# A change to a kernel

A Trainium2 kernel in raw Bass. Each change is traced through the code before it is run; then its result is given, and at the end why.

## The inputs

From the reference program:

~~~python
kernel_name = 'mk_adaln_d1_jaxref_r8_1e1e9a'
~~~

The reference program's inputs, by name, type and shape:

~~~text
L0_attn_x: float32 [8, 256, 128]
L0_attn_wq: float32 [128, 128]
L0_attn_bq: float32 [128]
L0_attn_wk: float32 [128, 128]
L0_attn_bk: float32 [128]
L0_attn_wv: float32 [128, 128]
L0_attn_bv: float32 [128]
L0_attn_wo: float32 [128, 128]
L0_attn_bo: float32 [128]
L0_ffn_Wqkv: float32 [6, 128, 3072]
L0_ffn_q_scale: float32 [6, 64]
L0_ffn_k_scale: float32 [6, 64]
L0_ffn_Wo: float32 [6, 1024, 128]
L0_ffn_ln_g: float32 [6, 128]
L0_ffn_ln_b: float32 [6, 128]
L0_ffn_W1: float32 [6, 128, 682]
L0_ffn_b1: float32 [6, 682]
L0_ffn_W2: float32 [6, 341, 128]
L0_ffn_b2: float32 [6, 128]
L0_c: float32 [8, 128]
L0_wmod: float32 [128, 768]
~~~

## The kernel

This version passes the check below. Parts that the changes do not touch are left out, as marked.

~~~python
import concourse.bass as bass
from concourse import mybir
from contextlib import ExitStack
BATCH, TOKENS, DIM = 8, 256, 128
COLS = BATCH * TOKENS
TILES = TOKENS // 128
HEADS = 16
LAYERS = 6
DH = 64
PAIRS = HEADS // 2
WINDOW = 32
WINDOWS = TOKENS // WINDOW
INNER = HEADS * DH
FF = int(DIM * 4 * 2 / 3)
FFC = 3
FFP = [128, 128, FF - 256]
WA = 6 * INNER + 4
WF = 2 * FF + FFC * DIM + 2 * FFC + 3
QK_SCALE = 8.0
LN_EPS = 1e-5
def adaln_kernel(nc, xT, cT, wmod, w_att1, v_att1, w_att, w_ffn, c_f32, c_bf16, out):
    f32 = mybir.dt.float32
    bf16 = mybir.dt.bfloat16
    ALU = mybir.AluOpType
    ACT = mybir.ActivationFunctionType
    X = mybir.AxisListType.X
    ds = bass.ds
    ctx = ExitStack()
    with ctx:
        def sb(name, shape, dt=f32):
            return ctx.enter_context(nc.sbuf_tensor(name, shape, dt))
        def sem(name):
            return ctx.enter_context(nc.semaphore(name))
        consts = sb("consts", [128, c_f32.shape[1]])
        at = [0]
# ... lines 36 to 51 left out
        ident_b = cb[:, 0:128]
        mask_b = [cb[:, 128 + 64 * t:192 + 64 * t] for t in range(TILES)]
        wa = sb("wa", [128, WA])
        wq, wq_r, wk, wk_r = [wa[:, INNER * j:INNER * (j + 1)].rearrange("p (c n) -> p c n", c=PAIRS)
                              for j in range(4)]
        wv = wa[:, 4 * INNER:5 * INNER].rearrange("p (v n) -> p v n", v=2)
        wo = wa[:, 5 * INNER:6 * INNER].rearrange("p (c n) -> p c n", c=PAIRS)
        qk_vec = wa[:, 6 * INNER:WA]
        wf = sb("wf", [128, WF])
        w1 = wf[:, 0:2 * FF]
        w2 = wf[:, 2 * FF:2 * FF + FFC * DIM].rearrange("p (c n) -> p c n", c=FFC)
# ... lines 63 to 96 left out
        c1.at = after_ln
# ... lines 98 to 118 left out
        c2 = Carve()
        c2.at = 0
        qk_tab = c2(4, TOKENS)
        PAD = WINDOW + TOKENS
        xs = [c2(PAD) for _ in range(2)]
        t_cos = [c2(2, TOKENS) for _ in range(2)]
        t_sin = [c2(2, TOKENS) for _ in range(2)]
        ln_at = c2.at
        sq = c2(2 * PAIRS, TOKENS)
        k0 = c2(PAIRS, TOKENS)
        nrm, nrm_c, rinv = c2(TOKENS), c2(TOKENS), c2(TOKENS)
        rq = [c2(TILES, 2, PAIRS) for _ in range(2)]
        qr = [c2(PAIRS, TOKENS) for _ in range(2)]
        kr = [c2(PAIRS, PAD) for _ in range(2)]
        vw_at = c2.at
        vw = [c2(WINDOWS, 512) for _ in range(2)]
        pr = [c2(HEADS, 2 * WINDOW) for _ in range(TILES)]
        mx, rs, rsi = [[c2(HEADS) for _ in range(TILES)] for _ in range(3)]
        pt = [c2(PAIRS, 128) for _ in range(TILES)]
        ow = [c2(PAIRS, 128) for _ in range(TILES)]
        ot = c2(PAIRS, TOKENS)
        c3 = Carve()
        c3.at = vw_at
        gl = [c3(512) for _ in range(FFC)]
        hh = [c3(512) for _ in range(FFC)]
        c4 = Carve()
        c4.at = ln_at
        f_c, f_q, f_s = c4(COLS), c4(COLS), c4(COLS)
        f_sd, f_rs = c4(16), c4(16)
        PS = [ctx.enter_context(nc.psum_tensor(f"ps{i}", [128, 512], f32)) for i in range(8)]
        pb, sbk, tb, ob = PS[0:2], PS[2:4], PS[4:6], PS[6:8]
        wb = PS[0:2] + PS[6:8]
        VB = (0, 1, 2, 3, 1, 2, 1, 2)
        S = {}
        def sems(*names):
            for n in names:
                S[n] = sem(n)
        sems("in_x", "in_mod", "in_const", "in_w1", "wa_in", "wf_in", "stored")
        sems("silu_e", "silu_done", "mod_mm", "mod_step", "mod_done")
        sems("mean_mm", "cent", "cent_sq", "var_mm", "sd_done", "rstd_done", "rstd_mm", "normed", "affine", "h_in")
        sems("a_qk", "a_qksb", "a_sq", "a_n2", "a_qa", "a_ka", "a_km", "a_sc", "a_cl", "a_sqrt", "a_vmm", "a_vs",
             "b_exp", "b_ri", "b_rw", "b_t", "b_pd", "b_pa", "b_pv", "b_r", "b_o", "b_on", "b_y", "b_tmp", "b_x")
        sems("pads", "tab", "xs_in", "qk_mm", "t_done", "sq_done", "add_done", "nrm_mm", "nrm_sd", "nrm_max", "rinv_done",
             "rq_mm", "rq_done", "kb_mm", "k_done", "v_mm", "v_done",
             "s_mm", "sc_done", "mx_done", "sub_done", "exp_done", "rs_sum", "rs_done", "tr_mm", "tr_out",
             "pv_mm", "o_done", "y_mm", "x_done")
        sems("fs_in", "h_mm", "gl_done", "hh_done", "y2_mm", "xf_done")
        block = ctx.enter_context(nc.Block())
        def batch(t, b):
            return t[:, ds(b * TOKENS, TOKENS)]
        def rep(ap, dim, n):
            ap = ap.unsqueeze(dim)
            shape = list(ap.shape)
            shape[dim] = n
            return ap.broadcast_to(shape)
        class Bank:
            def enter(self, last):
                self.last = last
            def take(self, pe, name, value):
                if self.last:
                    pe.wait_ge(S[self.last[0]], self.last[1])
                self.last = (name, value)
# ... lines 181 to 203 left out
        def ln_dve(dve, k, src, bc, bsd, brs):
            for n in range(4):
                dve.wait_ge(S["mean_mm"], 4 * k + n + 1)
                c = slice(512 * n, 512 * n + 512)
                dve.tensor_tensor(bc[:, c], src[:, c], pb[n % 2][:, :], ALU.subtract).then_inc(S["cent"], 1)
            dve.wait_ge(S["sd_done"], k + 1)
            dve.reciprocal(brs, bsd).then_inc(S["rstd_done"], 1)
            for n in range(4):
                dve.wait_ge(S["rstd_mm"], 4 * k + n + 1)
                c = slice(512 * n, 512 * n + 512)
                dve.tensor_tensor(bc[:, c], bc[:, c], pb[n % 2][:, :], ALU.mult).then_inc(S["normed"], 1)
# ... lines 215 to 226 left out
        LN_BUFS = dict(bc=ln_c, bq=ln_q, bsd=ln_sd, brs=ln_rs)
        LN_F = dict(bc=f_c, bq=f_q, bsd=f_sd, brs=f_rs)
        @block.sync
        def _(sp):
# ... lines 231 to 235 left out
            sp.dma_start(arena[:, after_ln:after_ln + 2560], w_att1).then_inc(S["in_w1"], 16)
            sp.dma_start(vec1, v_att1).then_inc(S["in_w1"], 16)
            sp.dma_start(wa[:, :], w_att[0, :, :]).then_inc(S["wa_in"], 16)
            sp.dma_start(wf[:, :], w_ffn[0, :, :]).then_inc(S["wf_in"], 16)
            with sp.Fori(0, LAYERS - 1) as l:
                sp.wait_ge(S["y_mm"], 8 * l + 8)
                sp.dma_start(wa[:, :], w_att[ds(l + 1, 1), :, :].rearrange("a p n -> (a p) n")).then_inc(S["wa_in"], 16)
                sp.wait_ge(S["xf_done"], 4 * l + 4)
                sp.dma_start(wf[:, :], w_ffn[ds(l + 1, 1), :, :].rearrange("a p n -> (a p) n")).then_inc(S["wf_in"], 16)
            sp.wait_ge(S["b_x"], 2 * BATCH + BATCH)
            sp.dma_start(out, xo[:, :]).then_inc(S["stored"], 16)
            sp.wait_ge(S["stored"], 16)
        @block.tensor
        def _(pe):
# ... lines 250 to 333 left out
            def dist_unit(UA, sa, UB, sb_):
                A, B = UA is not None, UB is not None
# ... lines 336 to 366 left out
            ln_pe(pe, 1, xo, ready1, ln_c, ln_q, ln_rs)
            banks = [Bank() for _ in wb]
            def qk(U, j):
                w = ((wq, wq_r), (wk, wk_r))[j // 4]
                for r in range(2):
                    n = 2 * (j % 2) + r
                    banks[n].take(pe, *(("sq_done", 8 * U + j + 1), ("t_done", 16 * U + 2 * j + 2))[r])
                    for c in range(2):
                        i = pe.matmul(wb[n][:, TOKENS * c:TOKENS * c + TOKENS], w[r][:, 2 * (j % 4) + c, :],
                                      xs[cur["sa"]][:, WINDOW:PAD], start=True, stop=True)
                    i.then_inc(S["qk_mm"], 1)
            def values(U, w):
                r = VB[w]
                banks[r].take(pe, "v_done", 8 * U + w + 1)
                for v in range(2):
                    i = pe.matmul(wb[r][64 * v:64 * v + 64, :], xs[cur["sa"]][:, WINDOW * w:WINDOW * w + 64],
                                  wv[:, v, :], start=True, stop=True)
                i.then_inc(S["v_mm"], 1)
            def norms(U):
                pe.wait_ge(S["sq_done"], 8 * U + 8)
                banks[0].take(pe, "nrm_sd", U + 1)
                for c in range(4):
                    for g in range(4):
                        i = pe.matmul(pb[0][32 * g:32 * g + 32, 0:TOKENS], slide[:, 30 - 2 * c:62 - 2 * c],
                                      sq[:, 4 * g + c, :], start=(c == 0), stop=(c == 3), skip_group_check=True)
                i.then_inc(S["nrm_mm"], 1)
            def q_norms(U):
                pe.wait_ge(S["rinv_done"], U + 1)
                for t in range(TILES):
                    i = pe.transpose(tb[0][:, 128 * t:128 * t + 128], rinv[:, 128 * t:128 * t + 128], ident)
                i.then_inc(S["rq_mm"], 1)
            def k_norms(U, j):
                banks[j].take(pe, "k_done", 4 * U + j + 1)
                for c in range(2):
                    i = pe.matmul(wb[j][:, TOKENS * c:TOKENS * c + TOKENS], k_sel[:, 2 * j + c, :], rinv,
                                  start=True, stop=True)
                i.then_inc(S["kb_mm"], 1)
            def scores(U, t, slot):
                if t == 0:
                    pe.wait_ge(S["add_done"], 8 * U + 8)
                    pe.wait_ge(S["k_done"], 4 * U + 4)
                    pe.wait_ge(S["rq_done"], U + 1)
                    pe.wait_ge(S["v_done"], 8 * U + 8)
                if not isinstance(U, int) or 4 * U + 2 * t > 0:
                    pe.wait_ge(S["sc_done"], 4 * U + 2 * t)
                for v in range(2):
                    pe.matmul(sbk[v][:, :], ident_b, rep(mask_b[t], 1, PAIRS), start=True, stop=False,
                              skip_group_check=True)
                for c in range(PAIRS):
                    for w in range(4):
                        W = 4 * t + w
                        for v in range(2):
                            p = slice(64 * v, 64 * v + 64)
                            i = pe.matmul(sbk[v][32 * w:32 * w + 32, 64 * c:64 * c + 64],
                                          qr[slot][p, c, 32 * W:32 * W + 32], kr[slot][p, c, 32 * W:32 * W + 64],
                                          start=False, stop=(c == PAIRS - 1), skip_group_check=True)
                i.then_inc(S["s_mm"], 1)
# ... lines 424 to 430 left out
            def p_t(U, t):
                pe.wait_ge(S["exp_done"], 2 * U + t + 1)
                if t == 0:
                    pe.wait_ge(S["rq_done"], U + 1)
                transposes(U, t, (0, 1)[t], pr[t].rearrange("p (c v) j -> p c (v j)", v=2))
            def o_t(U, t):
                pe.wait_ge(S["o_done"], 4 * U + 2 * t + 2)
                transposes(U, t, (2, 3)[t], ow[t])
            def pv(U, t, slot):
                for c in range(PAIRS):
                    for w in range(4):
                        for v in range(2):
                            p = slice(64 * v, 64 * v + 64)
                            i = pe.matmul(sbk[v][32 * w:32 * w + 32, 64 * c:64 * c + 64],
                                          pt[t][p, c, 32 * w:32 * w + 32],
                                          vw[slot][p, 4 * t + w, 64 * c:64 * c + 64], start=True, stop=True,
                                          skip_group_check=True)
                i.then_inc(S["pv_mm"], 1)
# ... lines 449 to 452 left out
                    i = pe.matmul(wb[3][:, 0:TOKENS], wo[:, c, :], ot[:, c, :], start=(c == 0), stop=(c == PAIRS - 1))
                i.then_inc(S["y_mm"], 1)
            cur = {}
            def win_unit(UA, sa, UB, sb_):
                A, B = UA is not None, UB is not None
                cur["sa"] = sa
                ua = UA if A else UB + 1
                for n in range(4):
                    banks[n].enter(("k_done", 4 * ua - 3 + n) if B else None)
                if A:
                    pe.wait_ge(S["xs_in"], 2 * UA + 2)
                    values(UA, 0)
                    values(UA, 1)
                if B:
                    scores(UB, 0, sb_)
                if A:
                    values(UA, 2)
                    values(UA, 3)
                if B:
                    scores(UB, 1, sb_)
                if A:
                    qk(UA, 0)
                    qk(UA, 1)
                if B:
                    p_t(UB, 0)
                if A:
                    qk(UA, 2)
                    qk(UA, 3)
                if B:
                    p_t(UB, 1)
                    pv(UB, 0, sb_)
                if A:
                    qk(UA, 4)
                    qk(UA, 5)
                if B:
                    o_t(UB, 0)
                    pv(UB, 1, sb_)
                if A:
                    qk(UA, 6)
                    qk(UA, 7)
                if B:
                    o_t(UB, 1)
                if A:
                    norms(UA)
                    for w in range(4, 8):
                        values(UA, w)
                if B:
                    out_proj(UB)
                if A:
                    if B:
                        pe.wait_ge(S["tr_out"], 8 * UB + 8)
                    q_norms(UA)
                    for j in range(4):
                        k_norms(UA, j)
            with pe.Fori(0, LAYERS) as l:
                pe.wait_ge(S["wa_in"], 16 * l + 16)
                win_unit(8 * l, 0, None, None)
                with pe.Fori(0, 3) as i2:
                    U = 8 * l + 2 * i2
                    win_unit(U + 1, 1, U, 0)
                    win_unit(U + 2, 0, U + 1, 1)
                win_unit(8 * l + 7, 1, 8 * l + 6, 0)
                win_unit(None, None, 8 * l + 7, 1)
                def ready2(pe):
                    pe.wait_ge(S["fs_in"], 3 * l + 3)
                ln_pe(pe, l + 2, f_s, ready2, f_c, f_q, f_rs)
# ... lines 519 to 544 left out
        def _(dve):
# ... lines 546 to 640 left out
            def dist_unit(UA, sa, UB, sb_):
                A, B = UA is not None, UB is not None
# ... lines 643 to 673 left out
            dist_unit(None, None, 7, 1)
            dve.wait_ge(S["b_x"], 2 * BATCH)
            ln_dve(dve, 1, xo, ln_c, ln_sd, ln_rs)
            def rotary(U, j, prologue):
                for r, dst in enumerate((t_cos, t_sin)):
                    dve.wait_ge(S["qk_mm"], 16 * U + 2 * j + r + 1)
                    if r == 0 and not (prologue and j < 2):
                        dve.wait_ge(S["add_done"], 8 * U + j - 1)
                    ins = nc.vector.tensor_tensor(dst[j % 2], wb[2 * (j % 2) + r][:, :].rearrange("p (c t) -> p c t", c=2),
                                                  rep(qk_tab[:, 2 * (j // 4) + r, :], 1, 2), ALU.mult)
                    ins.then_inc(S["t_done"], 1)
            def norm_inv(U):
                dve.wait_ge(S["nrm_sd"], U + 1)
                nc.vector.tensor_scalar(nrm_c, nrm, 1e-12, None, ALU.max).then_inc(S["nrm_max"], 1)
                dve.wait_ge(S["nrm_max"], U + 1)
                nc.vector.reciprocal(rinv, nrm_c).then_inc(S["rinv_done"], 1)
            def q_inv(U, slot):
                dve.wait_ge(S["rq_mm"], U + 1)
                nc.vector.tensor_scalar(rq[slot], tb[0][:, 0:256].rearrange("p (t g n) -> p t g n", t=2, g=4)[:, :, 0:2, 0:8],
                                        QK_SCALE, None, ALU.mult).then_inc(S["rq_done"], 1)
            def k_scale(U, j, slot):
                dve.wait_ge(S["kb_mm"], 4 * U + j + 1)
                dve.wait_ge(S["add_done"], 8 * U + 5 + j)
                nc.vector.tensor_tensor(kr[slot][:, 2 * j:2 * j + 2, WINDOW:PAD], k0[:, 2 * j:2 * j + 2, :],
                                        wb[j][:, :].rearrange("p (c t) -> p c t", c=2), ALU.mult)\
                    .then_inc(S["k_done"], 1)
            def scale_max(U, t, slot):
                dve.wait_ge(S["s_mm"], 2 * U + t + 1)
                p = pr[t].rearrange("p (c v) j -> p c v j", v=2)
                q = rq[slot].rearrange("p t g n -> p t (g n)")[:, t, :].rearrange("p (c v) -> p c v", v=2)
                for v in range(2):
                    nc.vector.tensor_tensor(p[:, :, v, :], sbk[v][:, :].rearrange("p (c j) -> p c j", c=PAIRS),
                                            rep(q[:, :, v], 2, 2 * WINDOW), ALU.mult).then_inc(S["sc_done"], 1)
                dve.wait_ge(S["sc_done"], 4 * U + 2 * t + 2)
                nc.vector.tensor_reduce(mx[t], pr[t], X, ALU.max).then_inc(S["mx_done"], 1)
            def row_sums(U, t):
                dve.wait_ge(S["exp_done"], 2 * U + t + 1)
                nc.vector.tensor_reduce(rs[t], pr[t], X, ALU.add).then_inc(S["rs_sum"], 1)
                dve.wait_ge(S["rs_sum"], 2 * U + t + 1)
                nc.vector.reciprocal(rsi[t], rs[t]).then_inc(S["rs_done"], 1)
            def o_norm(U, t):
                dve.wait_ge(S["pv_mm"], 2 * U + t + 1)
                dve.wait_ge(S["rs_done"], 2 * U + t + 1)
                o4 = ow[t].rearrange("p c (v n) -> p c v n", v=2)
                r3 = rsi[t].rearrange("p (c v) -> p c v", v=2)
                for v in range(2):
                    nc.vector.tensor_tensor(o4[:, :, v, :], sbk[v][:, :].rearrange("p (c n) -> p c n", c=PAIRS),
                                            rep(r3[:, :, v], 2, DH), ALU.mult).then_inc(S["o_done"], 1)
            def residual(U, b):
                dve.wait_ge(S["y_mm"], U + 1)
                nc.vector.tensor_tensor(batch(xi, b), wb[3][:, 0:TOKENS], batch(xi, b), ALU.add).then_inc(S["x_done"], 1)
            def win_unit(UA, sa, UB, sb_, b):
                A, B = UA is not None, UB is not None
                pro = not B
                if B:
                    scale_max(UB, 0, sb_)
                    scale_max(UB, 1, sb_)
                if A:
                    rotary(UA, 0, pro)
                    rotary(UA, 1, pro)
                if B:
                    row_sums(UB, 0)
                if A:
                    rotary(UA, 2, pro)
                    rotary(UA, 3, pro)
                if B:
                    row_sums(UB, 1)
                    o_norm(UB, 0)
                if A:
                    rotary(UA, 4, pro)
                    rotary(UA, 5, pro)
                if B:
                    o_norm(UB, 1)
                if A:
                    rotary(UA, 6, pro)
                    rotary(UA, 7, pro)
                    norm_inv(UA)
                if B:
                    residual(UB, b)
                if A:
                    q_inv(UA, sa)
                    if not pro:
                        dve.wait_ge(S["s_mm"], 2 * UA - 2)
                    for j in range(4):
                        k_scale(UA, j, sa)
            with dve.Fori(0, LAYERS) as l:
                dve.wait_ge(S["tab"], 4 * l + 4)
                win_unit(8 * l, 0, None, None, None)
                with dve.Fori(0, 3) as i2:
                    U = 8 * l + 2 * i2
                    win_unit(U + 1, 1, U, 0, 2 * i2)
                    win_unit(U + 2, 0, U + 1, 1, 2 * i2 + 1)
                win_unit(8 * l + 7, 1, 8 * l + 6, 0, 6)
                win_unit(None, None, 8 * l + 7, 1, 7)
                dve.wait_ge(S["fs_in"], 3 * l + 3)
                ln_dve(dve, l + 2, f_s, f_c, f_sd, f_rs)
                dve.wait_ge(S["wf_in"], 16 * l + 16)
# ... lines 771 to 792 left out
        def _(act):
# ... lines 794 to 834 left out
            def dist_unit(UA, sa, UB, sb_):
                A, B = UA is not None, UB is not None
# ... lines 837 to 863 left out
            ln_act(act, 1, ln_c, ln_q, ln_sd, xi, lambda b: mod[:, 4, b:b + 1], lambda b: mod[:, 3, b:b + 1])
            def shift_in(U, b, slot, prologue):
                if not prologue:
                    act.wait_ge(S["v_mm"], 8 * U - 8)
                nc.scalar.activation(xs[slot][0:64, WINDOW:PAD], xi[0:64, ds(b * TOKENS, TOKENS)], ACT.Copy)\
                    .then_inc(S["xs_in"], 1)
                nc.scalar.activation(xs[slot][64:128, WINDOW + 1:PAD], xi[64:128, ds(b * TOKENS, TOKENS - 1)], ACT.Copy)\
                    .then_inc(S["xs_in"], 1)
            def v_out(U, w, slot, prologue):
                act.wait_ge(S["v_mm"], 8 * U + w + 1)
                if w == 0 and not prologue:
                    act.wait_ge(S["pv_mm"], 2 * U - 2)
                nc.scalar.activation(vw[slot][:, w, :], wb[VB[w]][:, :], ACT.Copy).then_inc(S["v_done"], 1)
            def squares(U, j, prologue):
                act.wait_ge(S["t_done"], 16 * U + 2 * j + 1)
                if j == 0 and not prologue:
                    act.wait_ge(S["nrm_mm"], U)
                nc.scalar.activation(sq[:, 2 * j:2 * j + 2, :], wb[2 * (j % 2)][:, :].rearrange("p (c t) -> p c t", c=2), ACT.Square)\
                    .then_inc(S["sq_done"], 1)
            def norm_sqrt(U):
                act.wait_ge(S["nrm_mm"], U + 1)
                act.wait_ge(S["nrm_max"], U)
                nc.scalar.activation(nrm, pb[0][:, 0:TOKENS], ACT.Sqrt).then_inc(S["nrm_sd"], 1)
            def exps(U, t):
                act.wait_ge(S["sub_done"], 2 * U + t + 1)
                nc.scalar.activation(pr[t], pr[t], ACT.Exp).then_inc(S["exp_done"], 1)
            def tr_out(U, t, step, dst):
                for r in range(2):
                    act.wait_ge(S["tr_mm"], 8 * U + 2 * step + r + 1)
                    nc.scalar.activation(dst[:, 4 * r:4 * r + 4, :], tb[r][:, :].rearrange("p (c t) -> p c t", c=4),
                                         ACT.Copy).then_inc(S["tr_out"], 1)
            def p_out(U, t):
                tr_out(U, t, t, pt[t])
            def o_out(U, t):
                if t == 0:
                    act.wait_ge(S["y_mm"], U)
                tr_out(U, t, 2 + t, ot[:, :, 128 * t:128 * t + 128])
            def win_unit(UA, sa, UB, sb_, b):
                A, B = UA is not None, UB is not None
                pro = not B
                if A:
                    shift_in(UA, b, sa, pro)
                    for w in range(4):
                        v_out(UA, w, sa, pro)
                if B:
                    exps(UB, 0)
                if A:
                    squares(UA, 0, pro)
                    squares(UA, 1, pro)
                if B:
                    exps(UB, 1)
                    p_out(UB, 0)
                if A:
                    squares(UA, 2, pro)
                    squares(UA, 3, pro)
                if B:
                    p_out(UB, 1)
                if A:
                    squares(UA, 4, pro)
                    squares(UA, 5, pro)
                if B:
                    o_out(UB, 0)
                if A:
                    squares(UA, 6, pro)
                    squares(UA, 7, pro)
                if B:
                    o_out(UB, 1)
                if A:
                    norm_sqrt(UA)
                    v_out(UA, 4, sa, pro)
                    v_out(UA, 5, sa, pro)
                    v_out(UA, 6, sa, pro)
                    v_out(UA, 7, sa, pro)
            act.wait_ge(S["affine"], 16)
            act.wait_ge(S["pads"], 4)
            with act.Fori(0, LAYERS) as l:
                act.wait_ge(S["xf_done"], 4 * l)
                win_unit(8 * l, 0, None, None, 0)
                with act.Fori(0, 3) as i2:
                    U = 8 * l + 2 * i2
                    win_unit(U + 1, 1, U, 0, 2 * i2 + 1)
                    win_unit(U + 2, 0, U + 1, 1, 2 * i2 + 2)
                win_unit(8 * l + 7, 1, 8 * l + 6, 0, 7)
                win_unit(None, None, 8 * l + 7, 1, None)
                act.wait_ge(S["x_done"], 8 * l + 8)
                s3 = f_s.rearrange("p (b t) -> p b t", b=BATCH)
                x3 = xi[:, :].rearrange("p (b t) -> p b t", b=BATCH)
# ... lines 951 to 964 left out
        def _(pool):
# ... lines 966 to 976 left out
            for s in range(2):
                nc.gpsimd.memset(xs[s][:, 0:WINDOW + 1], 0.0).then_inc(S["pads"], 1)
                nc.gpsimd.memset(kr[s][:, :, 0:WINDOW], 0.0).then_inc(S["pads"], 1)
            def add(U, j, slot, prologue):
                pool.wait_ge(S["t_done"], 16 * U + 2 * j + 2)
                if j == 0 and not prologue:
                    pool.wait_ge(S["s_mm"], 2 * U - 2)
                    pool.wait_ge(S["k_done"], 4 * U)
                dst = qr[slot][:, 2 * j:2 * j + 2, :] if j < 4 else k0[:, 2 * (j - 4):2 * (j - 4) + 2, :]
                nc.gpsimd.tensor_tensor(dst, t_cos[j % 2], t_sin[j % 2], ALU.add).then_inc(S["add_done"], 1)
            def sub(U, t):
                pool.wait_ge(S["mx_done"], 2 * U + t + 1)
                nc.gpsimd.tensor_tensor(pr[t], pr[t], rep(mx[t], 2, 2 * WINDOW), ALU.subtract)\
                    .then_inc(S["sub_done"], 1)
            def win_unit(UA, sa, UB):
                A, B = UA is not None, UB is not None
                if B:
                    sub(UB, 0)
                    sub(UB, 1)
                if A:
                    for j in range(8):
                        add(UA, j, sa, not B)
            with pool.Fori(0, LAYERS) as l:
                pool.wait_ge(S["wa_in"], 16 * l + 16)
                pool.wait_ge(S["affine"], 8 * l + 16)
                for j in range(4):
# ... lines 1003 to 1005 left out
                with pool.Fori(0, 3) as i2:
                    U = 8 * l + 2 * i2
# ... lines 1008 to 1016 left out
    same = (p[:, None] // 32 == p[None, :] // 32) & (p[:, None] % 32 < 8)
# ... lines 1018 to 1043 left out
    seen = np.where(j < WINDOW, i <= j, j - WINDOW <= i)
# ... lines 1045 to 1047 left out
def kernel(**inputs):
# ... lines 1049 to 1065 left out
    swap = (np.arange(DH) + DH // 2) % DH
    qkv = g["L0_ffn_Wqkv"].reshape(LAYERS, DIM, 3, HEADS, DH)
    q, k, v = qkv[:, :, 0], qkv[:, :, 1], qkv[:, :, 2]
    two = lambda s: np.concatenate([s, s], 1)[:, :, None]
    qs, ks = g["L0_ffn_q_scale"], g["L0_ffn_k_scale"]
    w_att = np.concatenate(
        [m.reshape(LAYERS, DIM, INNER) for m in (q, q[..., swap], k, k[..., swap])]
        + [v.reshape(LAYERS, DIM, PAIRS, 2, DH).transpose(0, 1, 3, 2, 4).reshape(LAYERS, DIM, INNER),
           g["L0_ffn_Wo"].reshape(LAYERS, PAIRS, 128, DIM).transpose(0, 2, 1, 3).reshape(LAYERS, 128, INNER),
           two(qs), two(qs[:, swap]), two(ks), two(ks[:, swap])], 2)
# ... lines 1076 to 1089 left out
    args = [nc.dram_tensor(n, a.shape, _mybir.dt.from_np(a.dtype), kind="ExternalInput").ap() for n, a in arrays.items()]
    out = nc.dram_tensor("out", (DIM, COLS), _mybir.dt.float32, kind="ExternalOutput").ap()
# ... lines 1092 to 1095 left out
~~~

## The check

Each version is built for the chip and then run in the instruction-level simulator with its race detector on. The run must end, and the outputs must be finite and agree with the reference within bounds. A version can fail by a data race, a semaphore race, a deadlock, NaN or inf, wrong values, a read of memory that it has not written, or a refusal by the build. The simulator fills memory that was never written with NaN and refuses most reads of bytes that still belong to an earlier tile. The race detector takes semaphore waits and drains, with what follows from them, as order. Queue order serves between TensorE's matmuls and transposes, except in the row-tile case below; on another engine it does not order a compute instruction's write after an earlier compute instruction's read, whatever the distance. It also counts as data races, when nothing orders them, two engines on one PSUM bank and 32-partition quadrant, reads included; two matmuls from different row tiles of one tiling mode into one bank and quadrant; and two Pool instructions in which different Q7 cores both read or both write the same 16 partitions, the cores being counted from each operand's start partition. A wait on an engine's compute instruction covers its earlier compute instructions. Most reads of SBUF or PSUM bytes last written under another tensor's name are refused, padding included.

## Change 1, to the kernel above

~~~diff
--- before.py
+++ after.py
@@ -14,7 +14,7 @@
 FF = int(DIM * 4 * 2 / 3)
 FFC = 3
 FFP = [128, 128, FF - 256]
-WA = 6 * INNER + 4
+WA = 4 * INNER + 4
 WF = 2 * FF + FFC * DIM + 2 * FFC + 3
 QK_SCALE = 8.0
 LN_EPS = 1e-5
@@ -52,11 +52,10 @@
         ident_b = cb[:, 0:128]
         mask_b = [cb[:, 128 + 64 * t:192 + 64 * t] for t in range(TILES)]
         wa = sb("wa", [128, WA])
-        wq, wq_r, wk, wk_r = [wa[:, INNER * j:INNER * (j + 1)].rearrange("p (c n) -> p c n", c=PAIRS)
-                              for j in range(4)]
-        wv = wa[:, 4 * INNER:5 * INNER].rearrange("p (v n) -> p v n", v=2)
-        wo = wa[:, 5 * INNER:6 * INNER].rearrange("p (c n) -> p c n", c=PAIRS)
-        qk_vec = wa[:, 6 * INNER:WA]
+        wq, wk = [wa[:, INNER * j:INNER * (j + 1)].rearrange("p (c n) -> p c n", c=PAIRS) for j in range(2)]
+        wv = wa[:, 2 * INNER:3 * INNER].rearrange("p (v n) -> p v n", v=2)
+        wo = wa[:, 3 * INNER:4 * INNER].rearrange("p (c n) -> p c n", c=PAIRS)
+        qk_vec = wa[:, 4 * INNER:WA]
         wf = sb("wf", [128, WF])
         w1 = wf[:, 0:2 * FF]
         w2 = wf[:, 2 * FF:2 * FF + FFC * DIM].rearrange("p (c n) -> p c n", c=FFC)
@@ -121,24 +120,24 @@
         qk_tab = c2(4, TOKENS)
         PAD = WINDOW + TOKENS
         xs = [c2(PAD) for _ in range(2)]
-        t_cos = [c2(2, TOKENS) for _ in range(2)]
-        t_sin = [c2(2, TOKENS) for _ in range(2)]
         ln_at = c2.at
-        sq = c2(2 * PAIRS, TOKENS)
+        raw = c2(2 * PAIRS, TOKENS)
         k0 = c2(PAIRS, TOKENS)
         nrm, nrm_c, rinv = c2(TOKENS), c2(TOKENS), c2(TOKENS)
         rq = [c2(TILES, 2, PAIRS) for _ in range(2)]
         qr = [c2(PAIRS, TOKENS) for _ in range(2)]
         kr = [c2(PAIRS, PAD) for _ in range(2)]
+        swp = [c2(4, TOKENS) for _ in range(2)]
+        vraw = c2(TILES, 2, 512)
         vw_at = c2.at
         vw = [c2(WINDOWS, 512) for _ in range(2)]
         pr = [c2(HEADS, 2 * WINDOW) for _ in range(TILES)]
         mx, rs, rsi = [[c2(HEADS) for _ in range(TILES)] for _ in range(3)]
         pt = [c2(PAIRS, 128) for _ in range(TILES)]
-        ow = [c2(PAIRS, 128) for _ in range(TILES)]
+        ow = [p.rearrange("p (c v) j -> p c (v j)", v=2) for p in pr]
         ot = c2(PAIRS, TOKENS)
         c3 = Carve()
-        c3.at = vw_at
+        c3.at = vw_at + 512
         gl = [c3(512) for _ in range(FFC)]
         hh = [c3(512) for _ in range(FFC)]
         c4 = Carve()
@@ -148,7 +147,6 @@
         PS = [ctx.enter_context(nc.psum_tensor(f"ps{i}", [128, 512], f32)) for i in range(8)]
         pb, sbk, tb, ob = PS[0:2], PS[2:4], PS[4:6], PS[6:8]
         wb = PS[0:2] + PS[6:8]
-        VB = (0, 1, 2, 3, 1, 2, 1, 2)
         S = {}
         def sems(*names):
             for n in names:
@@ -158,8 +156,9 @@
         sems("mean_mm", "cent", "cent_sq", "var_mm", "sd_done", "rstd_done", "rstd_mm", "normed", "affine", "h_in")
         sems("a_qk", "a_qksb", "a_sq", "a_n2", "a_qa", "a_ka", "a_km", "a_sc", "a_cl", "a_sqrt", "a_vmm", "a_vs",
              "b_exp", "b_ri", "b_rw", "b_t", "b_pd", "b_pa", "b_pv", "b_r", "b_o", "b_on", "b_y", "b_tmp", "b_x")
-        sems("pads", "tab", "xs_in", "qk_mm", "t_done", "sq_done", "add_done", "nrm_mm", "nrm_sd", "nrm_max", "rinv_done",
-             "rq_mm", "rq_done", "kb_mm", "k_done", "v_mm", "v_done",
+        sems("pads", "tab", "xs_in", "qk_mm", "raw_done", "cos_done", "swp_in0", "swp_in1", "sin_done", "sq_done",
+             "add_done", "nrm_mm", "nrm_sd", "nrm_max", "rinv_done", "rq_mm", "rq_done", "kb_mm", "k_done",
+             "v_mm", "v_raw", "v_in0", "v_in1",
              "s_mm", "sc_done", "mx_done", "sub_done", "exp_done", "rs_sum", "rs_done", "tr_mm", "tr_out",
              "pv_mm", "o_done", "y_mm", "x_done")
         sems("fs_in", "h_mm", "gl_done", "hh_done", "y2_mm", "xf_done")
@@ -237,11 +236,34 @@
             sp.dma_start(vec1, v_att1).then_inc(S["in_w1"], 16)
             sp.dma_start(wa[:, :], w_att[0, :, :]).then_inc(S["wa_in"], 16)
             sp.dma_start(wf[:, :], w_ffn[0, :, :]).then_inc(S["wf_in"], 16)
+            def move_unit(H, slot):
+                U = 2 * H + slot
+                sp.wait_ge(S["v_raw"], 4 * U + 4)
+                for v in range(2):
+                    for n in range(4):
+                        for role in range(2):
+                            m = 1 if n + role == 4 else 2
+                            a = 64 * v + 32 - 32 * role
+                            dst = vw[slot][a:a + 32, n + role:n + role + 4 * m - 3:4, :]
+                            sp.dma_start(dst, vraw[32 * n:32 * n + 32, 0:m, v, :]).then_inc(S[f"v_in{slot}"], 16)
+                for g in range(4):
+                    sp.wait_ge(S["raw_done"], 8 * U + 2 * g + 2)
+                    for a in range(4):
+                        b = 32 * a
+                        e = b + 32 if a % 2 == 0 else b - 32
+                        sp.dma_start(swp[g % 2][b:b + 32, :, :], raw[e:e + 32, 4 * g:4 * g + 4, :])\
+                            .then_inc(S[f"swp_in{g % 2}"], 16)
+            def move_layer(l):
+                with sp.Fori(0, 4) as h:
+                    move_unit(4 * l + h, 0)
+                    move_unit(4 * l + h, 1)
             with sp.Fori(0, LAYERS - 1) as l:
+                move_layer(l)
                 sp.wait_ge(S["y_mm"], 8 * l + 8)
                 sp.dma_start(wa[:, :], w_att[ds(l + 1, 1), :, :].rearrange("a p n -> (a p) n")).then_inc(S["wa_in"], 16)
                 sp.wait_ge(S["xf_done"], 4 * l + 4)
                 sp.dma_start(wf[:, :], w_ffn[ds(l + 1, 1), :, :].rearrange("a p n -> (a p) n")).then_inc(S["wf_in"], 16)
+            move_layer(LAYERS - 1)
             sp.wait_ge(S["b_x"], 2 * BATCH + BATCH)
             sp.dma_start(out, xo[:, :]).then_inc(S["stored"], 16)
             sp.wait_ge(S["stored"], 16)
@@ -367,28 +389,25 @@
             ln_pe(pe, 1, xo, ready1, ln_c, ln_q, ln_rs)
             banks = [Bank() for _ in wb]
             def qk(U, j):
-                w = ((wq, wq_r), (wk, wk_r))[j // 4]
-                for r in range(2):
-                    n = 2 * (j % 2) + r
-                    banks[n].take(pe, *(("sq_done", 8 * U + j + 1), ("t_done", 16 * U + 2 * j + 2))[r])
-                    for c in range(2):
-                        i = pe.matmul(wb[n][:, TOKENS * c:TOKENS * c + TOKENS], w[r][:, 2 * (j % 4) + c, :],
-                                      xs[cur["sa"]][:, WINDOW:PAD], start=True, stop=True)
-                    i.then_inc(S["qk_mm"], 1)
-            def values(U, w):
-                r = VB[w]
-                banks[r].take(pe, "v_done", 8 * U + w + 1)
-                for v in range(2):
-                    i = pe.matmul(wb[r][64 * v:64 * v + 64, :], xs[cur["sa"]][:, WINDOW * w:WINDOW * w + 64],
-                                  wv[:, v, :], start=True, stop=True)
-                i.then_inc(S["v_mm"], 1)
+                w = (wq, wk)[j // 4]
+                n = j % 4
+                banks[n].take(pe, "raw_done", 8 * U + j + 1)
+                for c in range(2):
+                    i = pe.matmul(wb[n][:, TOKENS * c:TOKENS * c + TOKENS], w[:, 2 * n + c, :],
+                                  xs[cur["sa"]][:, WINDOW:PAD], start=True, stop=True)
+                i.then_inc(S["qk_mm"], 1)
+            def values(U, n):
+                banks[n].take(pe, "v_raw", 4 * U + n + 1)
+                a = WINDOW + 128 * (n // 2)
+                pe.matmul(wb[n][:, :], xs[cur["sa"]][:, a:a + 128], wv[:, n % 2, :], start=True, stop=True)\
+                    .then_inc(S["v_mm"], 1)
             def norms(U):
-                pe.wait_ge(S["sq_done"], 8 * U + 8)
+                pe.wait_ge(S["sq_done"], 4 * U + 4)
                 banks[0].take(pe, "nrm_sd", U + 1)
                 for c in range(4):
                     for g in range(4):
                         i = pe.matmul(pb[0][32 * g:32 * g + 32, 0:TOKENS], slide[:, 30 - 2 * c:62 - 2 * c],
-                                      sq[:, 4 * g + c, :], start=(c == 0), stop=(c == 3), skip_group_check=True)
+                                      raw[:, 4 * g + c, :], start=(c == 0), stop=(c == 3), skip_group_check=True)
                 i.then_inc(S["nrm_mm"], 1)
             def q_norms(U):
                 pe.wait_ge(S["rinv_done"], U + 1)
@@ -403,10 +422,10 @@
                 i.then_inc(S["kb_mm"], 1)
             def scores(U, t, slot):
                 if t == 0:
-                    pe.wait_ge(S["add_done"], 8 * U + 8)
+                    pe.wait_ge(S["add_done"], 4 * U + 4)
                     pe.wait_ge(S["k_done"], 4 * U + 4)
                     pe.wait_ge(S["rq_done"], U + 1)
-                    pe.wait_ge(S["v_done"], 8 * U + 8)
+                    pe.wait_ge(S[f"v_in{slot}"], 256 * cur["HB"] + 256)
                 if not isinstance(U, int) or 4 * U + 2 * t > 0:
                     pe.wait_ge(S["sc_done"], 4 * U + 2 * t)
                 for v in range(2):
@@ -453,9 +472,10 @@
                     i = pe.matmul(wb[3][:, 0:TOKENS], wo[:, c, :], ot[:, c, :], start=(c == 0), stop=(c == PAIRS - 1))
                 i.then_inc(S["y_mm"], 1)
             cur = {}
-            def win_unit(UA, sa, UB, sb_):
-                A, B = UA is not None, UB is not None
-                cur["sa"] = sa
+            def win_unit(HA, sa, HB, sb_):
+                A, B = HA is not None, HB is not None
+                UA, UB = 2 * HA + sa if A else None, 2 * HB + sb_ if B else None
+                cur["sa"], cur["HB"] = sa, HB
                 ua = UA if A else UB + 1
                 for n in range(4):
                     banks[n].enter(("k_done", 4 * ua - 3 + n) if B else None)
@@ -471,32 +491,28 @@
                 if B:
                     scores(UB, 1, sb_)
                 if A:
-                    qk(UA, 0)
-                    qk(UA, 1)
+                    for j in range(4):
+                        qk(UA, j)
                 if B:
                     p_t(UB, 0)
                 if A:
-                    qk(UA, 2)
-                    qk(UA, 3)
+                    qk(UA, 4)
                 if B:
                     p_t(UB, 1)
+                if A:
+                    qk(UA, 5)
+                if B:
                     pv(UB, 0, sb_)
                 if A:
-                    qk(UA, 4)
-                    qk(UA, 5)
+                    qk(UA, 6)
+                    qk(UA, 7)
                 if B:
                     o_t(UB, 0)
                     pv(UB, 1, sb_)
                 if A:
-                    qk(UA, 6)
-                    qk(UA, 7)
+                    norms(UA)
                 if B:
                     o_t(UB, 1)
-                if A:
-                    norms(UA)
-                    for w in range(4, 8):
-                        values(UA, w)
-                if B:
                     out_proj(UB)
                 if A:
                     if B:
@@ -506,13 +522,13 @@
                         k_norms(UA, j)
             with pe.Fori(0, LAYERS) as l:
                 pe.wait_ge(S["wa_in"], 16 * l + 16)
-                win_unit(8 * l, 0, None, None)
-                with pe.Fori(0, 3) as i2:
-                    U = 8 * l + 2 * i2
-                    win_unit(U + 1, 1, U, 0)
-                    win_unit(U + 2, 0, U + 1, 1)
-                win_unit(8 * l + 7, 1, 8 * l + 6, 0)
-                win_unit(None, None, 8 * l + 7, 1)
+                win_unit(4 * l, 0, None, None)
+                with pe.Fori(0, 3) as h:
+                    H = 4 * l + h
+                    win_unit(H, 1, H, 0)
+                    win_unit(H + 1, 0, H, 1)
+                win_unit(4 * l + 3, 1, 4 * l + 3, 0)
+                win_unit(None, None, 4 * l + 3, 1)
                 def ready2(pe):
                     pe.wait_ge(S["fs_in"], 3 * l + 3)
                 ln_pe(pe, l + 2, f_s, ready2, f_c, f_q, f_rs)
@@ -674,14 +690,25 @@
             dist_unit(None, None, 7, 1)
             dve.wait_ge(S["b_x"], 2 * BATCH)
             ln_dve(dve, 1, xo, ln_c, ln_sd, ln_rs)
-            def rotary(U, j, prologue):
-                for r, dst in enumerate((t_cos, t_sin)):
-                    dve.wait_ge(S["qk_mm"], 16 * U + 2 * j + r + 1)
-                    if r == 0 and not (prologue and j < 2):
-                        dve.wait_ge(S["add_done"], 8 * U + j - 1)
-                    ins = nc.vector.tensor_tensor(dst[j % 2], wb[2 * (j % 2) + r][:, :].rearrange("p (c t) -> p c t", c=2),
-                                                  rep(qk_tab[:, 2 * (j // 4) + r, :], 1, 2), ALU.mult)
-                    ins.then_inc(S["t_done"], 1)
+            dve.wait_ge(S["affine"], 16)
+            for s in range(2):
+                for v in range(2):
+                    nc.vector.memset(vw[s][64 * v:64 * v + 32, 0, :], 0.0).then_inc(S["pads"], 1)
+            def rot_dst(slot, g):
+                return qr[slot][:, 4 * g:4 * g + 4, :] if g < 2 else k0[:, 4 * g - 8:4 * g - 4, :]
+            def cos_part(U, g, slot, prologue):
+                dve.wait_ge(S["raw_done"], 8 * U + 2 * g + 2)
+                if g == 0 and not prologue:
+                    dve.wait_ge(S["s_mm"], 2 * U - 2)
+                if g == 2 and not prologue:
+                    dve.wait_ge(S["k_done"], 4 * U)
+                nc.vector.tensor_tensor(rot_dst(slot, g), raw[:, 4 * g:4 * g + 4, :],
+                                        rep(qk_tab[:, 2 * (g // 2), :], 1, 4), ALU.mult).then_inc(S["cos_done"], 1)
+            def sin_part(H, slot, g):
+                dve.wait_ge(S[f"swp_in{g % 2}"], 256 * H + 128 * slot + 64 * (g // 2) + 64)
+                s = swp[g % 2]
+                nc.vector.tensor_tensor(s, s, rep(qk_tab[:, 2 * (g // 2) + 1, :], 1, 4), ALU.mult)\
+                    .then_inc(S["sin_done"], 1)
             def norm_inv(U):
                 dve.wait_ge(S["nrm_sd"], U + 1)
                 nc.vector.tensor_scalar(nrm_c, nrm, 1e-12, None, ALU.max).then_inc(S["nrm_max"], 1)
@@ -693,7 +720,7 @@
                                         QK_SCALE, None, ALU.mult).then_inc(S["rq_done"], 1)
             def k_scale(U, j, slot):
                 dve.wait_ge(S["kb_mm"], 4 * U + j + 1)
-                dve.wait_ge(S["add_done"], 8 * U + 5 + j)
+                dve.wait_ge(S["add_done"], 4 * U + 3 + j // 2)
                 nc.vector.tensor_tensor(kr[slot][:, 2 * j:2 * j + 2, WINDOW:PAD], k0[:, 2 * j:2 * j + 2, :],
                                         wb[j][:, :].rearrange("p (c t) -> p c t", c=2), ALU.mult)\
                     .then_inc(S["k_done"], 1)
@@ -722,31 +749,34 @@
             def residual(U, b):
                 dve.wait_ge(S["y_mm"], U + 1)
                 nc.vector.tensor_tensor(batch(xi, b), wb[3][:, 0:TOKENS], batch(xi, b), ALU.add).then_inc(S["x_done"], 1)
-            def win_unit(UA, sa, UB, sb_, b):
-                A, B = UA is not None, UB is not None
+            def win_unit(HA, sa, HB, sb_, b):
+                A, B = HA is not None, HB is not None
+                UA, UB = 2 * HA + sa if A else None, 2 * HB + sb_ if B else None
                 pro = not B
                 if B:
                     scale_max(UB, 0, sb_)
                     scale_max(UB, 1, sb_)
                 if A:
-                    rotary(UA, 0, pro)
-                    rotary(UA, 1, pro)
+                    cos_part(UA, 0, sa, pro)
+                    cos_part(UA, 1, sa, pro)
                 if B:
                     row_sums(UB, 0)
                 if A:
-                    rotary(UA, 2, pro)
-                    rotary(UA, 3, pro)
+                    sin_part(HA, sa, 0)
                 if B:
                     row_sums(UB, 1)
+                if A:
+                    sin_part(HA, sa, 1)
+                    cos_part(UA, 2, sa, pro)
+                if B:
                     o_norm(UB, 0)
                 if A:
-                    rotary(UA, 4, pro)
-                    rotary(UA, 5, pro)
+                    cos_part(UA, 3, sa, pro)
+                    sin_part(HA, sa, 2)
                 if B:
                     o_norm(UB, 1)
                 if A:
-                    rotary(UA, 6, pro)
-                    rotary(UA, 7, pro)
+                    sin_part(HA, sa, 3)
                     norm_inv(UA)
                 if B:
                     residual(UB, b)
@@ -758,13 +788,13 @@
                         k_scale(UA, j, sa)
             with dve.Fori(0, LAYERS) as l:
                 dve.wait_ge(S["tab"], 4 * l + 4)
-                win_unit(8 * l, 0, None, None, None)
-                with dve.Fori(0, 3) as i2:
-                    U = 8 * l + 2 * i2
-                    win_unit(U + 1, 1, U, 0, 2 * i2)
-                    win_unit(U + 2, 0, U + 1, 1, 2 * i2 + 1)
-                win_unit(8 * l + 7, 1, 8 * l + 6, 0, 6)
-                win_unit(None, None, 8 * l + 7, 1, 7)
+                win_unit(4 * l, 0, None, None, None)
+                with dve.Fori(0, 3) as h:
+                    H = 4 * l + h
+                    win_unit(H, 1, H, 0, 2 * h)
+                    win_unit(H + 1, 0, H, 1, 2 * h + 1)
+                win_unit(4 * l + 3, 1, 4 * l + 3, 0, 6)
+                win_unit(None, None, 4 * l + 3, 1, 7)
                 dve.wait_ge(S["fs_in"], 3 * l + 3)
                 ln_dve(dve, l + 2, f_s, f_c, f_sd, f_rs)
                 dve.wait_ge(S["wf_in"], 16 * l + 16)
@@ -864,22 +894,32 @@
             ln_act(act, 1, ln_c, ln_q, ln_sd, xi, lambda b: mod[:, 4, b:b + 1], lambda b: mod[:, 3, b:b + 1])
             def shift_in(U, b, slot, prologue):
                 if not prologue:
-                    act.wait_ge(S["v_mm"], 8 * U - 8)
+                    act.wait_ge(S["qk_mm"], 8 * U - 8)
                 nc.scalar.activation(xs[slot][0:64, WINDOW:PAD], xi[0:64, ds(b * TOKENS, TOKENS)], ACT.Copy)\
                     .then_inc(S["xs_in"], 1)
                 nc.scalar.activation(xs[slot][64:128, WINDOW + 1:PAD], xi[64:128, ds(b * TOKENS, TOKENS - 1)], ACT.Copy)\
                     .then_inc(S["xs_in"], 1)
-            def v_out(U, w, slot, prologue):
-                act.wait_ge(S["v_mm"], 8 * U + w + 1)
-                if w == 0 and not prologue:
+            def v_out(H, n, slot, prologue):
+                U = 2 * H + slot
+                act.wait_ge(S["v_mm"], 4 * U + n + 1)
+                if n == 0 and not prologue:
+                    act.wait_ge(S[f"v_in{1 - slot}"], 256 * H + 256 * slot)
+                if n == 3 and not prologue:
                     act.wait_ge(S["pv_mm"], 2 * U - 2)
-                nc.scalar.activation(vw[slot][:, w, :], wb[VB[w]][:, :], ACT.Copy).then_inc(S["v_done"], 1)
-            def squares(U, j, prologue):
-                act.wait_ge(S["t_done"], 16 * U + 2 * j + 1)
+                nc.scalar.activation(vraw[:, n // 2, n % 2, :], wb[n][:, :], ACT.Copy).then_inc(S["v_raw"], 1)
+            def raw_out(U, j, prologue):
+                act.wait_ge(S["qk_mm"], 8 * U + j + 1)
                 if j == 0 and not prologue:
                     act.wait_ge(S["nrm_mm"], U)
-                nc.scalar.activation(sq[:, 2 * j:2 * j + 2, :], wb[2 * (j % 2)][:, :].rearrange("p (c t) -> p c t", c=2), ACT.Square)\
-                    .then_inc(S["sq_done"], 1)
+                if j % 2 and not (prologue and j < 4):
+                    act.wait_ge(S["add_done"], 4 * U + j // 2 - 1)
+                nc.scalar.activation(raw[:, 2 * j:2 * j + 2, :], wb[j % 4][:, :].rearrange("p (c t) -> p c t", c=2),
+                                     ACT.Copy).then_inc(S["raw_done"], 1)
+            def squares(H, slot, g):
+                act.wait_ge(S["cos_done"], 4 * (2 * H + slot) + g + 1)
+                act.wait_ge(S[f"swp_in{g % 2}"], 256 * H + 128 * slot + 64 * (g // 2) + 64)
+                r4 = raw[:, 4 * g:4 * g + 4, :]
+                nc.scalar.activation(r4, r4, ACT.Square).then_inc(S["sq_done"], 1)
             def norm_sqrt(U):
                 act.wait_ge(S["nrm_mm"], U + 1)
                 act.wait_ge(S["nrm_max"], U)
@@ -898,53 +938,51 @@
                 if t == 0:
                     act.wait_ge(S["y_mm"], U)
                 tr_out(U, t, 2 + t, ot[:, :, 128 * t:128 * t + 128])
-            def win_unit(UA, sa, UB, sb_, b):
-                A, B = UA is not None, UB is not None
+            def win_unit(HA, sa, HB, sb_, b):
+                A, B = HA is not None, HB is not None
+                UA, UB = 2 * HA + sa if A else None, 2 * HB + sb_ if B else None
                 pro = not B
                 if A:
                     shift_in(UA, b, sa, pro)
-                    for w in range(4):
-                        v_out(UA, w, sa, pro)
+                    for n in range(4):
+                        v_out(HA, n, sa, pro)
                 if B:
                     exps(UB, 0)
                 if A:
-                    squares(UA, 0, pro)
-                    squares(UA, 1, pro)
+                    for j in range(4):
+                        raw_out(UA, j, pro)
                 if B:
                     exps(UB, 1)
                     p_out(UB, 0)
                 if A:
-                    squares(UA, 2, pro)
-                    squares(UA, 3, pro)
+                    raw_out(UA, 4, pro)
                 if B:
                     p_out(UB, 1)
                 if A:
-                    squares(UA, 4, pro)
-                    squares(UA, 5, pro)
+                    raw_out(UA, 5, pro)
+                    squares(HA, sa, 0)
+                    squares(HA, sa, 1)
+                    raw_out(UA, 6, pro)
+                    raw_out(UA, 7, pro)
                 if B:
                     o_out(UB, 0)
                 if A:
-                    squares(UA, 6, pro)
-                    squares(UA, 7, pro)
+                    squares(HA, sa, 2)
+                    squares(HA, sa, 3)
+                    norm_sqrt(UA)
                 if B:
                     o_out(UB, 1)
-                if A:
-                    norm_sqrt(UA)
-                    v_out(UA, 4, sa, pro)
-                    v_out(UA, 5, sa, pro)
-                    v_out(UA, 6, sa, pro)
-                    v_out(UA, 7, sa, pro)
             act.wait_ge(S["affine"], 16)
-            act.wait_ge(S["pads"], 4)
+            act.wait_ge(S["pads"], 8)
             with act.Fori(0, LAYERS) as l:
                 act.wait_ge(S["xf_done"], 4 * l)
-                win_unit(8 * l, 0, None, None, 0)
-                with act.Fori(0, 3) as i2:
-                    U = 8 * l + 2 * i2
-                    win_unit(U + 1, 1, U, 0, 2 * i2 + 1)
-                    win_unit(U + 2, 0, U + 1, 1, 2 * i2 + 2)
-                win_unit(8 * l + 7, 1, 8 * l + 6, 0, 7)
-                win_unit(None, None, 8 * l + 7, 1, None)
+                win_unit(4 * l, 0, None, None, 0)
+                with act.Fori(0, 3) as h:
+                    H = 4 * l + h
+                    win_unit(H, 1, H, 0, 2 * h + 1)
+                    win_unit(H + 1, 0, H, 1, 2 * h + 2)
+                win_unit(4 * l + 3, 1, 4 * l + 3, 0, 7)
+                win_unit(None, None, 4 * l + 3, 1, None)
                 act.wait_ge(S["x_done"], 8 * l + 8)
                 s3 = f_s.rearrange("p (b t) -> p b t", b=BATCH)
                 x3 = xi[:, :].rearrange("p (b t) -> p b t", b=BATCH)
@@ -977,13 +1015,11 @@
             for s in range(2):
                 nc.gpsimd.memset(xs[s][:, 0:WINDOW + 1], 0.0).then_inc(S["pads"], 1)
                 nc.gpsimd.memset(kr[s][:, :, 0:WINDOW], 0.0).then_inc(S["pads"], 1)
-            def add(U, j, slot, prologue):
-                pool.wait_ge(S["t_done"], 16 * U + 2 * j + 2)
-                if j == 0 and not prologue:
-                    pool.wait_ge(S["s_mm"], 2 * U - 2)
-                    pool.wait_ge(S["k_done"], 4 * U)
-                dst = qr[slot][:, 2 * j:2 * j + 2, :] if j < 4 else k0[:, 2 * (j - 4):2 * (j - 4) + 2, :]
-                nc.gpsimd.tensor_tensor(dst, t_cos[j % 2], t_sin[j % 2], ALU.add).then_inc(S["add_done"], 1)
+            def add(U, g, slot):
+                pool.wait_ge(S["cos_done"], 4 * U + g + 1)
+                pool.wait_ge(S["sin_done"], 4 * U + g + 1)
+                dst = qr[slot][:, 4 * g:4 * g + 4, :] if g < 2 else k0[:, 4 * g - 8:4 * g - 4, :]
+                nc.gpsimd.tensor_tensor(dst, dst, swp[g % 2], ALU.add).then_inc(S["add_done"], 1)
             def sub(U, t):
                 pool.wait_ge(S["mx_done"], 2 * U + t + 1)
                 nc.gpsimd.tensor_tensor(pr[t], pr[t], rep(mx[t], 2, 2 * WINDOW), ALU.subtract)\
@@ -994,8 +1030,8 @@
                     sub(UB, 0)
                     sub(UB, 1)
                 if A:
-                    for j in range(8):
-                        add(UA, j, sa, not B)
+                    for g in range(4):
+                        add(UA, g, sa)
             with pool.Fori(0, LAYERS) as l:
                 pool.wait_ge(S["wa_in"], 16 * l + 16)
                 pool.wait_ge(S["affine"], 8 * l + 16)
@@ -1069,7 +1105,7 @@
     two = lambda s: np.concatenate([s, s], 1)[:, :, None]
     qs, ks = g["L0_ffn_q_scale"], g["L0_ffn_k_scale"]
     w_att = np.concatenate(
-        [m.reshape(LAYERS, DIM, INNER) for m in (q, q[..., swap], k, k[..., swap])]
+        [m.reshape(LAYERS, DIM, INNER) for m in (q, k)]
         + [v.reshape(LAYERS, DIM, PAIRS, 2, DH).transpose(0, 1, 3, 2, 4).reshape(LAYERS, DIM, INNER),
            g["L0_ffn_Wo"].reshape(LAYERS, PAIRS, 128, DIM).transpose(0, 2, 1, 3).reshape(LAYERS, 128, INNER),
            two(qs), two(qs[:, swap]), two(ks), two(ks[:, swap])], 2)
~~~

### Trace

1. Hunks in order.
   - `WA` 6148 to 4100 columns; `wq_r`, `wk_r` go; `wv`, `wo`, `qk_vec` move down.
   - Arena: `t_cos`, `t_sin` and a separate `ow` go; `sq` becomes `raw`; `swp` and `vraw` come; `ow` becomes a view of `pr`; `c3.at = vw_at + 512`.
   - `VB` goes; semaphores `raw_done`, `cos_done`, `swp_in0/1`, `sin_done`, `v_raw`, `v_in0/1` come.
   - SP gains `move_unit`/`move_layer`: 16 value DMAs and 16 swap DMAs per unit.
   - PE: `qk` has one product on bank `j % 4`; `values` has four full-bank products; order changed.
   - DVE: pad memsets, `cos_part`, `sin_part`. ACT: `raw_out`, in-place `squares`, new `v_out`. Pool: four in-place adds. Host weights lose the swapped copies.

2. Space and shapes. Out of c2: 1024 + 1024 + 2048 floats; in: `swp` 2048 and `vraw` 2·2·512 = 2048. The net is zero, and `wa` shrinks by 8 KiB. Host columns are 2·1024 + 1024 + 1024 + 4 = 4100 = `WA`. Closed.

3. Do the value moves fill `vw` as before? The old `vw[64v+i, w]` held padded token 32w-32+i. Now `vraw[p, t, v]` holds token 128t+p. Role 0, n=0: a=64v+32, slice 0:5:4, windows 0 and 4. Role 1, n=2: a=64v, slice 3:8:4, windows 3 and 7. Role 1, n=3: m=1, slice 4:5:4, window 4 from t=0. The previous halves reach windows 1 to 7, and window 0 is left to the memset. Both sides are [32, m, 512], with partitions only in dim 0.

4. Do the zero pads live through six layers? They are written once, at `vw[s][64 * v:64 * v + 32, 0, :]`. `gl` and `hh` take 3072 floats from vw_at+512 to vw_at+3584; vw[0] window 0 ends at +512 and vw[1] starts at +4096. No move writes those partitions of window 0. Before use, `act.wait_ge(S["pads"], 8)` counts 4 Pool and 4 DVE increments; `v_raw`, the moves and `v_in` carry this to PE. The memset comes after `dve.wait_ge(S["affine"], 16)`, so the first block's last normalisation is done. The pads hold.

5. `v_in` counts. Sixteen DMAs give 256 per unit and slot; `scores` waits 256·HB+256. Can a later unit's increments fill the count? The same slot's next moves need `v_raw` 4U+4, whose n=3 copy waits `pv_mm` 2U-2, the last product of unit U-2, itself after that unit's scores. That also protects `vw` from being overwritten. For `vraw`, `v_out` n=0 waits `v_in{1 - slot}` at 256H+256·slot: slot 0, H=1 gives v_in1 ≥ 256 (unit 1); slot 1, H=0 gives v_in0 ≥ 256 (unit 0). At a layer start the waits are skipped, and `act.wait_ge(S["xf_done"], 4 * l)` stands in. The Trainium skill's page on DMA warns that two DMAs in flight on one semaphore can satisfy a partial count; here every wait takes the complete total, with no later batch in flight.

6. Swap DMAs. Quarter a=0 reads 32, a=1 reads 0, a=2 reads 96, a=3 reads 64: the half swap within each 64-row head. It replaces `wq_r`, and the table column with `qs[:, swap]` is kept, so the value is the same. Each g adds 64; the wait 256H+128·slot+64(g//2)+64 for H=0, slot 1, g=2 is 256, the fourth batch on swp_in0. Overwrite of `swp[g % 2]`: odd j=2g+1 waits `add_done` 4U+g-1, so adds through g-2 are done; for g=0 that is unit U-1's g=2. SP waits `raw_done` 8U+2g+2, which includes that j. In the prologue g=2 waits 4U+1, the add for g=0. Safe.

7. `raw` hazards. In-place `squares` waits `cos_done` (DVE read ended, and the copy with it) and `swp_in` (DMA read ended). `norms` waits `sq_done` 4U+4. The next unit's `raw_out` j=0 waits `nrm_mm` U. No access is left unordered.

8. `qr` and `k0` are now written first by DVE. g=0 waits `s_mm` 2U-2, scores of U-2; g=2 waits `k_done` 4U, the `k0` readers of U-1. Pool waits both `cos_done` and `sin_done`. `k_scale` waits 4U+3+j//2: j=0,1 need g=2, j=2,3 need g=3. The waits taken from Pool are thus on DVE.

9. `ow` over `pr`. `o_norm` waits `pv_mm`, after the PE transposes of `pr[t]`; `row_sums` waited `rs_sum` and `exp_done`. The next unit's `scale_max` waits `s_mm`, issued on PE after `o_t` and covering it. No loss.

10. Banks. `values(n)` then `qk` on bank n: take waits `v_raw`, then `raw_done`. Bank 0 goes to `norms` after `raw_done` 8U+5, then `nrm_sd`, then `k_done`. `enter` with 4ua-3+n equals the previous unit's `k_done` for j=n. Row tiles are full for `values`, `qk` and `norms`. `xs` reuse waits `qk_mm` 8U-8, and `qk` follows `values` on PE. Part of `out_proj` and `transposes` is left out; their calls keep their places: `p_t(1)` before `pv(0)`, `o_t(0)` before `pv(1)`.

11. Could the new order deadlock, for a middle unit with UA=U and UB=U-1? ACT `raw_out(5)` needs add g=0: cos0 needs raw 0,1; sin0 comes after `row_sums(0)`, which needs `exps(0)`, already issued; SP's swap 0 comes after the value moves, whose copies are done. PE `qk(4)` needs raw 0; `qk(5)` comes after `p_t(1)`, which needs `exps(1)`, before raw 4 on ACT. `raw_out(7)` needs add g=1: sin1 after `row_sums(1)`. `o_out(0)` needs o_norm0, after cos2, which needs raw 4,5. `squares(3)` needs cos3, after o_norm0, and swap 3. `norms` sits after `pv(1)`, which needs only `o_t(0)` and `p_out(1)`. `o_out(1)` follows `norm_sqrt`; o_norm1 needs sin2 and `pv(1)`. `norm_inv` and `residual` then go through. With A or B absent the chains only shorten. SP runs `move_layer(l)` before the next `wa` load, and nothing in layer l waits on that load. No cycle.

12. Arena reuse by the feed-forward: `f_c`, `f_q`, `f_s` cover 6144 floats from `ln_at`, that is `raw` and `k0`, as `sq` and `k0` were. The DMA reads of `raw` end before `x_done`; the next writes follow `xf_done`.

13. Weighing: no fault was found. The riskiest new access is the DMA overwrite of `swp`, closed by `act.wait_ge(S["add_done"], 4 * U + j // 2 - 1)`; next is the persistent pad, closed by `c3.at = vw_at + 512`. The forecast is a pass, with some doubt over the unprinted lines.

Verdict before the run: it passes the check (chance of passing: 84 in 100).

### Result

The version passed the check.

## Why change 1 passed

A near version failed with a data race:

~~~text
RaceCondition: Serialization hazard (Pool instruction with Q7 core 4 writing SBUF partitions 64-79 then Pool instruction with Q7 core 0 writing SBUF partitions 64-79): the earlier instruction is Pool instruction #46 and engine Pool is only synchronized with Pool instructions through #44 when the current instruction issues; two Q7 cores both reading, or both writing, the same 16 SBUF partitions at the same time can corrupt data and hang the Pool engine (seen on trn2 hardware). Make the Pool engine wait for the earlier instruction's completion before it issues the current one.
Earlier instruction:
[cut]
~~~

From that version to this one:

~~~diff
--- before.py
+++ after.py
@@ -691,4 +691,8 @@
             dve.wait_ge(S["b_x"], 2 * BATCH)
             ln_dve(dve, 1, xo, ln_c, ln_sd, ln_rs)
+            dve.wait_ge(S["affine"], 16)
+            for s in range(2):
+                for v in range(2):
+                    nc.vector.memset(vw[s][64 * v:64 * v + 32, 0, :], 0.0).then_inc(S["pads"], 1)
             def rot_dst(slot, g):
                 return qr[slot][:, 4 * g:4 * g + 4, :] if g < 2 else k0[:, 4 * g - 8:4 * g - 4, :]
@@ -1012,6 +1016,4 @@
                 nc.gpsimd.memset(xs[s][:, 0:WINDOW + 1], 0.0).then_inc(S["pads"], 1)
                 nc.gpsimd.memset(kr[s][:, :, 0:WINDOW], 0.0).then_inc(S["pads"], 1)
-                for v in range(2):
-                    nc.gpsimd.memset(vw[s][64 * v:64 * v + 32, 0, :], 0.0).then_inc(S["pads"], 1)
             def add(U, g, slot):
                 pool.wait_ge(S["cos_done"], 4 * U + g + 1)
~~~

The easiest break was the zero pad of `vw`. The near version wrote it on Pool: `nc.gpsimd.memset(vw[s][64 * v:64 * v + 32, 0, :], 0.0)`, straight after `nc.gpsimd.memset(kr[s][:, :, 0:WINDOW], 0.0)`, with no wait between.

The rule comes from the message: two Pool instructions must not have different Q7 cores both reading, or both writing, the same 16 partitions unless Pool waits for the earlier instruction's completion before it issues the later one. Cores are counted from the operand's start partition. A full 128-partition memset has core 4 on 64-79; the v=1 memset starts at 64, so core 0 writes 64-79. That matches the message's cores and partitions. The pair is likely the `kr` memset, #46, and the v=1 `vw` memset; the cut message does not name them. That the bytes differ does not help, since the rule goes by partitions.

The passing version writes the pad with `nc.vector.memset(...)`, which involves no Q7 cores. The printed Pool memsets, `add` and `sub` operands all take full partitions from start 0, so each core keeps its own 16. `dve.wait_ge(S["affine"], 16)` stands before the memsets, and `act.wait_ge(S["pads"], 8)` counts four Pool and four DVE increments.

On a chip. No chip run of this version is shown, and a pass in the simulator leaves that open.

The trace in hindsight. The forecast was right, but the decisive hazard was not tested. Step 4 came nearest: it counted "4 Pool and 4 DVE" increments, yet did not ask why the pad is written on DVE, nor count Q7 cores from a start at partition 64. 

Recounted: 16 DMAs give 256 per unit and slot; `gl` and `hh` end at vw_at+3584, below +4096; `f_c`, `f_q`, `f_s` take 6144 floats, equal to `raw` plus `k0`.

Steps 10 and 11 lean on left-out `transposes` and `out_proj`, as step 10 says. The run settles those doubts, the `swp` overwrite and the deadlock question for the checker only.

To carry over. When a change adds or moves a Pool instruction whose operand starts above partition 0, count its Q7 cores from that start and compare them with those of the other Pool instructions wherever Pool does not wait for the earlier instruction's completion before it issues the later one, even if the bytes differ.
